# A change to a kernel

A Trainium2 kernel in Tile for eight cores. Each change is traced through the code before it is run; then its result is given, and at the end why.

## The inputs

From the reference program:

~~~python
kernel_name = 'mk_flamingo_gated_d1_seqx_r4_59e8da'
~~~

The reference program's inputs, by name, type and shape, before any split over the cores:

~~~text
x: bfloat16 [4, 512, 512]
fside_BxS2xS2_0: bfloat16 [4, 512, 512]
ctx_1024: bfloat16 [4, 512, 256]
g_xattn: bfloat16 [1]
g_ffn: bfloat16 [1]
L0_ffn_gate_w: bfloat16 [16, 512]
L0_ffn_w_gate: bfloat16 [16, 512, 352]
L0_ffn_w_up: bfloat16 [16, 512, 352]
L0_ffn_w_down: bfloat16 [16, 352, 512]
L0_ffn_ws_gate: bfloat16 [512, 704]
L0_ffn_ws_up: bfloat16 [512, 704]
L0_ffn_ws_down: bfloat16 [704, 512]
~~~

## The kernel

This version passes the check below. Parts that the changes do not touch are left out, as marked.

~~~python
import concourse.bass as bass
from concourse import mybir
from concourse.libnrt import ArmIdentity, get_dma_mask_from_physical
F32 = mybir.dt.float32
BF = mybir.dt.bfloat16
F16 = mybir.dt.float16
I32 = mybir.dt.int32
U32 = mybir.dt.uint32
U16 = mybir.dt.uint16
ALU = mybir.AluOpType
AF = mybir.ActivationFunctionType
AX = mybir.AxisListType
E = mybir.EngineType
GROUPS = [list(range(8))]
CORES = ("core_a", "core_b", "hbm")
PAIRS = ("core_a", "core_b")
EPS = 1e-6
LN_EPS = 1e-5
MAGIC = 1536.0
BIG = 2048.0
ROWS = 2304
MCH = [(0, 128), (128, 128), (256, 96)]
SCH = [(0, 128), (128, 128), (256, 128), (384, 128), (512, 128), (640, 64)]
def input_shard_spec():
    return {
        "x": (PAIRS, "hbm", None),
        "fside_BxS2xS2_0": (PAIRS, None, None),
        "ctx_1024": (PAIRS, None, None),
        "L0_ffn_w_gate": (CORES, None, None),
        "L0_ffn_w_up": (CORES, None, None),
        "L0_ffn_w_down": (CORES, None, None),
    }
def kernel(tc, ins, outs):
    nc = tc.nc
    V, S, G, T = nc.vector, nc.scalar, nc.gpsimd, nc.tensor
    x_in, w_in, dw_in = ins["x"], ins["fside_BxS2xS2_0"], ins["ctx_1024"]
    out = outs[0]
    phys = {ArmIdentity(k, n=128).logical: k for k in range(128)}
    def after(ins_, *events):
        for e in events:
            tc.add_manual_dep(
                ins_.ins, e.ins.name,
                mybir.DependencyInfo(mybir.DependencyClass.Sync, mybir.DependencyReason.DATA),
                reason="load order",
            )
        return ins_
# ... lines 47 to 53 left out
        tc.manual_schedule(engines={E.PE, E.Activation, E.DVE, E.Pool, E.SP}),
    ):
        def st(shape, dt=F32, name=None, pool=None, **k):
            return (pool or sp).tile(shape, dt, name=name, **k)
        def ps(shape, dt=F32):
            return pp.tile(shape, dt, name="ps", tag="ps")
        def fl(t):
            return t[:].rearrange("p a b -> p (a b)")
# ... lines 62 to 69 left out
        gw_sb = st([16, 512], BF, "gw_sb", wp)
        nc.sync.dma_start(out=gw_sb[:], in_=ins["L0_ffn_gate_w"][:, :])
        gx_sb = st([128, 2], BF, "gx_sb", wp)
        nc.sync.dma_start(out=gx_sb[:, 0:1], in_=ins["g_xattn"][:].rearrange("(o k) -> o k", o=1).broadcast_to([128, 1]))
        nc.sync.dma_start(out=gx_sb[:, 1:2], in_=ins["g_ffn"][:].rearrange("(o k) -> o k", o=1).broadcast_to([128, 1]))
        par = pid % 2
        spp = nc.sync.partition_id()
# ... lines 77 to 79 left out
        xg = nc.dram_tensor("xg", [2560, 514], U16)
        wt = nc.dram_tensor("wt", [2560, 16], F16)
        yp = nc.dram_tensor("yp", [ROWS, 512], BF)
        e255d = nc.dram_tensor("e255d", [16, 512], BF)
# ... lines 84 to 94 left out
        def table(f):
            S.activation(warm[:], lneps[:], f)
# ... lines 97 to 106 left out
        V.tensor_scalar(out=id32[:], in0=iota_f[:], scalar1=col[:], scalar2=None, op0=ALU.is_equal)
# ... lines 108 to 110 left out
        id16 = st([128, 128], F16, "id16", cp)
        S.copy(id16[:], id32[:])
        hot = fp.tile([128, 512], F32, name="hot")
        def heat(n, cols=512):
            for _ in range(n):
                T.matmul(hot[:, 0:cols], zero[:, 0:128], zero[:, 0:cols], start=True, stop=True)
# ... lines 117 to 122 left out
        with cc_ctx as cc:
            sems = cc.sems
            def send(i, dst, src, **kind):
                return cc.remote_dma_broadcast_einops(dst, src, remote_sem=sems[i], **kind)
            def bcast(i, dst, src, **kind):
                inc = send(i, dst, src, **kind)
                return cc.wait_inc(sems[i], inc, acquire=[dst])
            def stats(src, j, mv):
                b6 = rp.tile([128, 6], F32, name="b6")
                V.bn_stats(out=b6[:], in_=src)
                V.bn_aggr(out=mv[:, j], in_=b6[:])
            def rowbc(colt, n, b=None, lo=0):
                b = b or ps([128, n, 128])
                for c in range(n):
                    T.transpose(b[:, lo + c], colt[:, lo + c:lo + c + 1].broadcast_to([128, 128]), id32[:])
                return b
# ... lines 139 to 160 left out
            def iota_part(i):
                G.tensor_scalar(out=iotaL[:, 32 * i:32 * i + 32], in0=iota_i[:, 32 * i:32 * i + 32].unsqueeze(2).broadcast_to([128, 32, 16]), scalar1=-BIG, scalar2=None, op0=ALU.add)
# ... lines 163 to 197 left out
            def colmax_t(t, n):
                p = ps([128, n, 128], BF)
                for c in range(n):
                    T.transpose(p[:, c], t[:, c * 128:(c + 1) * 128], idb[:])
                return p
            def colmax(p, n, name):
                m = st([128, n], F32, name + "m")
                V.tensor_reduce(out=m[:], in_=p[:], axis=AX.X, op=ALU.max, apply_absolute_value=True)
                m1 = st([128, n], F32, name + "m1")
                V.tensor_scalar(out=m1[:], in0=m[:], scalar1=EPS, scalar2=None, op0=ALU.max)
                r = st([128, n], F32, name + "r")
                V.reciprocal(r[:], m1[:])
                return r
# ... lines 211 to 222 left out
            for o in range(2):
                for c in range(4):
                    T.transpose(dp[:, o, c * 128:(c + 1) * 128], dw_sb[:, c, o * 128:(o + 1) * 128], idb[:])
            S.copy(dwT[:], dp[:])
            x1 = st([128, 2, 512], F32, "x1")
            adw, qb = [x1[:, o].bitcast(BF).rearrange("p (a b) -> p a b", a=4) for o in range(2)]
            heat(6)
            cdm = st([128, 2], F32, "cdm")
            def cd_max(o):
                V.tensor_reduce(out=cdm[:, o:o + 1], in_=dwT[:, o], axis=AX.X, op=ALU.max, apply_absolute_value=True)
            wsg = st([128, 4, 704], BF, "wsg", wp)
            sg_in = ins["L0_ffn_ws_gate"].rearrange("(c p) i -> p c i", p=128)
            nc.sync.dma_start(out=wsg[:, 0:2], in_=sg_in[:, 0:2])
            after(nc.sync.dma_start(out=wsg[:, 2:4], in_=sg_in[:, 2:4]), got1)
            wsu = st([128, 4, 704], BF, "wsu", wp)
            nc.sync.dma_start(out=wsu[:], in_=ins["L0_ffn_ws_up"].rearrange("(c p) i -> p c i", p=128))
            wg, wu, wd = [], [], []
            def load_expert(k, got=None):
                a = st([128, 4, 352], BF, f"wg{k}", wp)
                ld = nc.sync.dma_start(out=a[:], in_=ins["L0_ffn_w_gate"][k].rearrange("(c p) i -> p c i", p=128))
                if got is not None:
                    after(ld, got)
                b = st([128, 4, 352], BF, f"wu{k}", wp)
                nc.sync.dma_start(out=b[:], in_=ins["L0_ffn_w_up"][k].rearrange("(c p) i -> p c i", p=128))
                c = st([128, 3, 512], BF, f"wd{k}", wp)
                nc.sync.dma_start(out=c[:, 0:2], in_=ins["L0_ffn_w_down"][k, 0:256].rearrange("(c p) h -> p c h", p=128))
                nc.sync.dma_start(out=c[0:96, 2], in_=ins["L0_ffn_w_down"][k, 256:352])
                wg.append(a); wu.append(b); wd.append(c)
            load_expert(0)
            def smooth(mx, n, wr, name):
                pm = mx
                q = st([128, n], F32, name + "q")
                V.scalar_tensor_tensor(out=q[:], in0=pm[:], scalar=EPS, in1=wr[:], op0=ALU.max, op1=ALU.mult)
                s = st([128, n], F32, name + "s")
                S.activation(s[:], q[:], AF.Sqrt)
                s2 = st([128, n], F32, name + "s2")
                V.tensor_scalar(out=s2[:], in0=s[:], scalar1=EPS, scalar2=None, op0=ALU.max)
                r = st([128, n], F32, name + "r")
                V.reciprocal(r[:], s2[:])
                return s2, r
# ... lines 263 to 271 left out
            def scales(rm, sc, inv):
                V.tensor_scalar(out=sc, in0=rm, scalar1=EPS, scalar2=1.0 / 127.0, op0=ALU.max, op1=ALU.mult)
                V.reciprocal(inv, sc)
            def rowmax(mag, row, acc, n):
                junk = rp.tile([128, n], BF, name=f"junk{n}")
                V.tensor_tensor_reduce(out=junk[:], in0=mag, in1=row, scale=1.0, scalar=0.0, op0=ALU.mult, op1=ALU.max, accum_out=acc)
            def quant(src, inv, nk, eng=None):
                q = rp.tile([128, nk * 128], F16, name=f"q{nk}{eng is V}")
                if eng is V:
                    V.tensor_scalar(out=q[:], in0=src, scalar1=inv, scalar2=MAGIC, op0=ALU.mult, op1=ALU.add)
                else:
                    S.activation(q[:], src, AF.Copy, scale=inv, bias=MAGIC)
                p = ps([128, nk, 128], F16)
                for k in range(nk):
                    T.transpose(p[:, k], q[:, k * 128:(k + 1) * 128], id16[:])
                return p
            def evac(eng, dst, p):
                if eng is S:
                    S.activation(dst, p[:], AF.Copy, bias=-MAGIC)
                else:
                    V.tensor_scalar(out=dst, in0=p[:], scalar1=-MAGIC, scalar2=None, op0=ALU.add)
# ... lines 293 to 306 left out
            def mine(t, i):
                return t[:, bass.ds(par + 2 * i, 1)].rearrange("p o d -> p (o d)")
            def w_max(i):
                rowmax(mine(aw, i), fl(sb), w1_(wm, i), 512)
            def x_max(j):
                rowmax(ax[:, j], fl(rb), w1_(xm, j), 512)
            def sc_(rm, sc):
                V.tensor_scalar(out=sc, in0=rm, scalar1=EPS, scalar2=1.0 / 127.0, op0=ALU.max, op1=ALU.mult)
            S.copy(sbS[:], fl(sb2))
            S.copy(rbS[:], fl(rb))
            G.tensor_tensor(out=ws[:, 1], in0=mine(w_sb, 1), in1=sbS[:], op=ALU.mult)
            G.tensor_tensor(out=xs[:, 0], in0=xn[:, 0], in1=rbS[:], op=ALU.mult)
# ... lines 319 to 348 left out
            heat(1)
            S.copy(xscb[:], fl(xscb_p))
            table(AF.Silu)
            tg = st([128, 2], F32, "tg", cp)
# ... lines 353 to 373 left out
            def hid(o, i):
                V.scalar_tensor_tensor(out=hs[:, o, i], in0=hp[o, i][:], scalar=w1_(scales_of(o), i), in1=xscb[:], op0=ALU.mult, op1=ALU.mult)
                if i == 0:
                    S.activation(sg[:, o], hs[:, o, 0], AF.Silu)
            def unit(o):
                V.tensor_tensor(out=aT[:, o], in0=sg[:, o], in1=hs[:, o, 1], op=ALU.mult)
            def unit_max(o):
                V.tensor_reduce(out=ama[:, o:o + 1], in_=aT[:, o], axis=AX.X, op=ALU.max, apply_absolute_value=True)
# ... lines 382 to 399 left out
            table(AF.Sqrt)
            S.copy(gwT[:], pg[:])
            S.copy(xT, pxT[:])
            tmp3 = st([128, 4, 16], F32, "tmp3")
            def split3(eng, src, pieces, n, last=None):
                t = tmp3[:, 0:n]
                eng.tensor_copy(pieces[:, :, 0], src[:])
                eng.tensor_tensor(out=t, in0=src[:], in1=pieces[:, :, 0], op=ALU.subtract)
                eng.tensor_copy(pieces[:, :, 1], t)
                (last or eng).tensor_tensor(out=pieces[:, :, 2], in0=t, in1=pieces[:, :, 1], op=ALU.subtract)
            def sum3(out_, p):
                V.tensor_reduce(out=out_[:], in_=p[:].rearrange("p a s e -> p a e s"), axis=AX.X, op=ALU.add)
# ... lines 412 to 419 left out
            wsd = st([128, 6, 512], BF, "wsd", wp)
            after(nc.sync.dma_start(out=wsd[:, 0:5], in_=ins["L0_ffn_ws_down"][0:640].rearrange("(c p) h -> p c h", p=128)), got2)
            nc.sync.dma_start(out=wsd[0:64, 5], in_=ins["L0_ffn_ws_down"][640:704])
            nc.sync.dma_start(out=xg[1024:1280].rearrange("(p j) d -> p (j d)", j=2), in_=zero[:, 0:1028].bitcast(U16))
            nc.sync.dma_start(out=wt[1024:1280].rearrange("(p j) d -> p (j d)", j=2), in_=zero[:, 0:32].bitcast(F16))
            yz = yp[:, :].rearrange("(q p j) d -> p q (j d)", p=128, j=2)
            def zero_rows(q0, q1):
                return nc.sync.dma_start(out=yz[:, q0:q1], in_=zero[:, 0:1024].unsqueeze(1).broadcast_to([128, q1 - q0, 1024]))
# ... lines 428 to 449 left out
            def ints(c):
                V.tensor_scalar(out=qb[:, c], in0=qd[:, c], scalar1=-MAGIC, scalar2=None, op0=ALU.add)
            def row_max(p, m):
                V.tensor_reduce(out=m, in_=p[:], axis=AX.X, op=ALU.max, apply_absolute_value=True)
            sp_ = rowbc(s3, 2)
            sp2 = rowbc(s3, 2)
            def ds_max(c):
                rowmax(adw[:, c], fl(sp_), dm[:, c:c + 1], 256)
            def sc_inv(c0, c1):
                sc_(dm[:, c0:c1], dsc[:, c0:c1])
                return lambda: V.reciprocal(dinv[:, c0:c1], dsc[:, c0:c1])
            V.tensor_scalar(out=asT[:, 0], in0=aT[:, 0], scalar1=r3[:, 0:1], scalar2=None, op0=ALU.mult)
            S.activation(asT[:, 1], aT[:, 1], AF.Copy, scale=r3[:, 1:2])
            S.copy(srow, fl(sp2))
            for c in range(3):
                G.tensor_tensor(out=wsn[:, c], in0=dw_sb[:, c], in1=srow, op=ALU.mult)
# ... lines 466 to 488 left out
            qs = [qd[:, c] for c in range(4)] + [rp.tile([128, 256], F16, name="qa") for c in range(2)]
            tq = [ps([128, 2, 256], F16) for c in range(3)]
            def quant_q(n, eng):
                src, inv_ = (wsn[:, n], dinv[:, n:n + 1]) if n < 4 else (pa_[n - 4][:], ainv[:, n - 4:n - 3])
                if eng is V:
                    V.tensor_scalar(out=qs[n], in0=src, scalar1=inv_, scalar2=MAGIC, op0=ALU.mult, op1=ALU.add)
                else:
                    S.activation(qs[n], src, AF.Copy, scale=inv_, bias=MAGIC)
            def turn_q(n):
                for k in range(2):
                    T.transpose(tq[n // 2][:, k, (n % 2) * 128:(n % 2) * 128 + 128], qs[n][:, k * 128:(k + 1) * 128], id16[:])
# ... lines 500 to 514 left out
            evac(S, dqT[:, :, 0:256], te0)
            S.copy(dscb[:], fl(dscb_p))
            gs3 = st([128, 4, 3, 16], BF, "gs3")
            gp = ps([128, 2, 3, 16])
# ... lines 519 to 548 left out
                for k in range(2):
                    T.matmul(y[:], aqT[:, k, j * 128:(j + 1) * 128], dqT[:, k], start=(k == 0), stop=(k == 1))
                yp_.append(y)
            hiT = st([128, 4, 256], BF, "hiT")
            o12 = st([128, 2, 2, 16], F32, "o12")
            own = st([128, 2, 16], F16, "own")
            lgm = st([128, 2, 18], F32, "lgm")
            lg = lgm[:, :, 0:16]
            z = st([128, 2], F32, "z")
            def centered(j, lo=0, hi=512):
                V.scalar_tensor_tensor(out=xcb[:, j, lo:hi], in0=t1[:, j, lo:hi], scalar=mean[:, j:j + 1], in1=x_sb[:, j, lo:hi], op0=ALU.subtract, op1=ALU.add)
            def mean_x1(j):
                V.tensor_scalar(out=mean[:, j:j + 1], in0=sum1[:, j:j + 1], scalar1=1.0 / 512.0, scalar2=mv[:, j, 0:1], op0=ALU.mult, op1=ALU.add)
            def gather_x(j, lo=0, hi=512):
                return send(3, xg[1280 * j:1280 * j + 1024, lo:hi].rearrange("(r p) d -> r p d", r=8), xcb[:, j, lo:hi].bitcast(U16), repeat="R p f -> S R p f", local_sem=sems[14])
            V.scalar_tensor_tensor(out=t1[:, 0], in0=yp_[0][:], scalar=asc[:, 0:1], in1=dscb[:], op0=ALU.mult, op1=ALU.mult, accum_out=sum1[:, 0:1])
            S.activation(t1[:, 1], yp_[1][:], AF.Copy, scale=asc[:, 1:2])
            lg2 = ps([128, 2, 3, 16])
            for j in range(2):
                for k in range(2):
                    T.matmul(lg2[:, j].rearrange("p s e -> p (s e)"), aqT[:, k, j * 128:(j + 1) * 128], gq3[:, k].rearrange("p s e -> p (s e)"), start=(k == 0), stop=(k == 1))
            heat(6)
            mean_x1(0)
            sum3(lg, lg2)
            centered(0, 0, 256)
            inc = gather_x(0, 0, 256)
            G.tensor_tensor(out=t1[:, 1], in0=t1[:, 1], in1=dscb[:], op=ALU.mult)
            for j in range(2):
                V.scalar_tensor_tensor(out=lg[:, j], in0=lg[:, j], scalar=asc[:, j:j + 1], in1=lgx[:, j], op0=ALU.mult, op1=ALU.add)
            for j in range(2):
                V.max(out=m8[:, j], in_=lg[:, j])
            for j in range(2):
                V.max_index(out=i8[:, j], in_max=m8[:, j], in_values=lg[:, j])
            for e in range(2):
                V.tensor_tensor(out=o12[:, e], in0=iota_f[:, 0:16].unsqueeze(1).broadcast_to([128, 2, 16]), in1=i8[:, :, e:e + 1].broadcast_to([128, 2, 16]), op=ALU.is_equal)
            V.tensor_tensor(out=own[:], in0=o12[:, 0], in1=o12[:, 1], op=ALU.add)
            bcast(2, m_all[:], fl(own), repeat="R p f -> S p R f")
            centered(0, 256, 512)
            inc += gather_x(0, 256, 512)
            S.activation(sq[:, 0, 0:256], xcb[:, 0, 0:256], AF.Square, accum_out=vhalf[:])
            S.activation(vbias[:], vhalf[:], AF.Identity, bias=lneps[:], scale=1.0 / 512.0)
            def row_scale(j, bias=lneps):
                S.activation(sd2[:, j:j + 1], var[:, j:j + 1], AF.Sqrt, bias=bias[:], scale=1.0 / 512.0)
                V.reciprocal(rs2[:, j], sd2[:, j:j + 1])
            def normed(j):
                S.activation(xb[:, j], xcb[:, j], AF.Copy, scale=rs2[:, j])
                p = ps([128, 4, 128], BF)
                for c in range(4):
                    T.transpose(p[:, c], xb[:, j, c * 128:(c + 1) * 128], idb[:])
                return p
            V.tensor_copy(lgm[:, :, 16:18], m8[:, :, 0:2])
            S.activation(sq[:, 1], t1[:, 1], AF.Copy, accum_out=sum1[:, 1:2])
            S.activation(sq[:, 0, 256:512], xcb[:, 0, 256:512], AF.Square, accum_out=var[:, 0:1])
            mean_x1(1)
            Mk = st([128, 2, 16], F16, "Mk")
            Mkf = fl(Mk)
            V.tensor_copy(Mk[:].rearrange("p k (r j) -> p k r j", j=2),
                          m_all[:].rearrange("p r (j e) -> p r j e", j=2)[:, :, :, bass.ds(pid * 2, 2)].rearrange("p r j k -> p k r j"))
            centered(1, 0, 256)
            inc += gather_x(1, 0, 256)
            heat(7)
            cnt = st([32, 1], F16, "cnt")
            ge = st([128, 2, 16], F32, "ge")
            lo = st([128, 2, 16], F16, "lo")
            R = st([128, 2, 16, 2], F16, "R")
            L = st([128, 2, 128, 16], F16, "L")
            idx = st([128, 2, 2], U32, "idx")
            row = st([128, 2, 2], U32, "row")
            spare = st([128, 2, 2], F32, "spare")
            xe = st([128, 2, 2, 514], U16, "xe")
            xw = st([128, 2, 2, 16], F16, "xw")
            pcnt = ps([32, 1])
            T.matmul(pcnt[:], Mkf, ones[:, 0:1], start=True, stop=True)
            pos = ps([128, 2, 16])
            T.matmul(fl(pos), utri[:], Mkf, start=True, stop=False)
            T.matmul(fl(pos), nbig[:], Mkf, start=False, stop=False)
            V.tensor_copy(cnt[:], pcnt[:])
            T.matmul(fl(pos), cnt[:].broadcast_to([32, 128]), ut32[:], start=False, stop=True)
            row_scale(0, vbias)
            centered(1, 256, 512)
            inc += gather_x(1, 256, 512)
            heat(2)
            V.tensor_scalar(out=ge[:], in0=pos[:], scalar1=128.0 - BIG, scalar2=None, op0=ALU.is_ge)
            V.scalar_tensor_tensor(out=lo[:], in0=ge[:], scalar=-128.0, in1=pos[:], op0=ALU.mult, op1=ALU.add)
            G.tensor_tensor(out=R[:, :, :, 1], in0=vc[:].unsqueeze(1).broadcast_to([128, 2, 16]), in1=ge[:], op=ALU.mult)
            G.tensor_tensor(out=R[:, :, :, 0], in0=vc[:].unsqueeze(1).broadcast_to([128, 2, 16]), in1=R[:, :, :, 1], op=ALU.subtract)
            pxb0 = normed(0)
            S.activation(sq[:, 1], xcb[:, 1], AF.Square, accum_out=var[:, 1:2])
            S.activation(sd2[:, 1:2], var[:, 1:2], AF.Sqrt, bias=lneps[:], scale=1.0 / 512.0)
            hc = S.copy(hiT[:, :, 0:128], pxb0[:])
            after(zero_rows(5, 7), hc)
            pi_ = ps([128, 2, 32, 2])
            pi = [pi_[:, k] for k in range(2)]
            def slots(k, i):
                V.tensor_tensor(out=L[:, k, :, i:i + 8], in0=iotaL[:, :, i:i + 8], in1=lo[:, k, i:i + 8].unsqueeze(1).broadcast_to([128, 128, 8]), op=ALU.is_equal)
            slots(0, 0)
            slots(0, 8)
            V.reciprocal(rs2[:, 1], sd2[:, 1:2])
            inc += send(3, xg[:, 512:514].rearrange("(j q) d -> j q d", j=2)[:, 0:1024].rearrange("j (r p) d -> r p j d", r=8), rs2[:].bitcast(U16), repeat="R p j f -> S R p j f", local_sem=sems[14])
            last_gather = [None]
            def locate(k, lo_=0, hi_=16):
                for i in range(lo_, hi_):
                    T.matmul(pi[k], L[:, k, :, i], R[:, k, i].unsqueeze(1).broadcast_to([128, 32, 2]), start=(i == 0), stop=(i == 15))
            def index(k):
                V.tensor_scalar(out=idx[:, k], in0=pi[k][:, 0], scalar1=1024.0, scalar2=None, op0=ALU.add)
            def rows(k):
                V.scalar_tensor_tensor(out=spare[:, k], in0=pi[k][:, 0], scalar=0.0, in1=dump[:], op0=ALU.is_equal, op1=ALU.mult)
                V.scalar_tensor_tensor(out=row[:, k], in0=pi[k][:, 0], scalar=1024.0, in1=spare[:, k], op0=ALU.add, op1=ALU.add)
            def gather(k, *hhs):
                for hh in hhs or (0, 1):
                    last_gather[0] = G.indirect_dma_start(out=xe[:, k, hh], out_offset=None, in_=xg[:, :],
                                         in_offset=bass.IndirectOffsetOnAxis(ap=idx[:, k, hh:hh + 1], axis=0))
            aS = st([128, 6, 256], BF, "aS")
            wvb = st([128, 2, 80], BF, "wvb")
            G.memset(wvb[:], 0.0)
            def up_mm(wt, xT, o, n, p=None):
                p = p if p is not None else ps([128, 256])
                for k in range(4):
                    T.matmul(p[0:n], wt[:, k, o:o + n], xT[:, k], start=(k == 0), stop=(k == 3))
                return p
            def up_act(dst, pgt, put, n):
                gs = rp.tile([128, 256], F32, name="gs")
                S.activation(gs[0:n], pgt[0:n], AF.Silu)
                V.tensor_tensor(out=dst, in0=gs[0:n], in1=put[0:n], op=ALU.mult)
            def up_half(wt, o, n, j, p):
                t = slice(j * 128, j * 128 + 128)
                for k in range(4):
                    T.matmul(p[0:n, t], wt[:, k, o:o + n], hiT[:, k, t], start=(k == 0), stop=(k == 3))
            def up_piece(wt_g, wt_u, xT, dst, o, n):
                up_act(dst, up_mm(wt_g, xT, o, n), up_mm(wt_u, xT, o, n), n)
            def shared(m):
                o, n = SCH[m]
                up_piece(wsg, wsu, hiT, aS[0:n, m], o, n)
            def weigh(k):
                for hh in (1, 0):
                    G.indirect_dma_start(out=xw[:, k, hh], out_offset=None, in_=wt[:, :],
                                         in_offset=bass.IndirectOffsetOnAxis(ap=idx[:, k, hh:hh + 1], axis=0))
            sh = [ps([128, 2, 256]) for m in range(2)]
            locate(0, 0, 8)
            locate(0, 8, 16)
            up_half(wsg, 0, 128, 0, sh[0][:, 0])
            up_half(wsu, 0, 128, 0, sh[0][:, 1])
            pxb1 = normed(1)
            slots(1, 0)
            index(0)
            slots(1, 8)
            V.tensor_copy(hiT[:, :, 128:256], pxb1[:])
            locate(1, 0, 8)
            up_half(wsg, 128, 128, 0, sh[1][:, 0])
            up_half(wsu, 128, 128, 0, sh[1][:, 1])
            locate(1, 8, 16)
            table(AF.Silu)
            V.tensor_scalar(out=hrs[:], in0=rs2[:, :, 0], scalar1=0.5, scalar2=None, op0=ALU.mult)
            V.scalar_tensor_tensor(out=nb[:], in0=m8[:, :, 0], scalar=-1.0, in1=hrs[:], op0=ALU.mult, op1=ALU.mult)
            index(1)
            for j in range(2):
                S.activation(th[:, j], lgm[:, j], AF.Tanh, bias=nb[:, j:j + 1], scale=hrs[:, j:j + 1])
            for m in range(2):
                up_half(wsg, 128 * m, 128, 1, sh[m][:, 0])
                up_half(wsu, 128 * m, 128, 1, sh[m][:, 1])
            cc.wait_inc(sems[3], inc, acquire=[xg[:, :]])
            gather(0)
            gather(1)
            after(zero_rows(7, 9), last_gather[0])
            rz = st([128, 2], F32, "rz")
            w12 = st([128, 2, 2, 16], F32, "w12")
            wown = st([128, 2, 16], F16, "wown")
            ew = st([128, 2, 2], F32, "ew")
            V.tensor_scalar(out=ex[:], in0=th[:], scalar1=-1.0, scalar2=1.0, op0=ALU.mult, op1=ALU.add)
            V.reciprocal(ex[:], ex[:])
            V.scalar_tensor_tensor(out=fl(ex), in0=fl(th), scalar=1.0, in1=fl(ex), op0=ALU.add, op1=ALU.mult)
            up_act(aS[:, 0], sh[0][:, 0], sh[0][:, 1], 128)
            V.tensor_reduce(out=z[:], in_=ex[:, :, 0:16], axis=AX.X, op=ALU.add)
            r00 = xe[:, 0, 0, 0:512].bitcast(BF)
            for h in range(2):
                V.tensor_scalar(out=r00[:, 256 * h:256 * h + 256], in0=r00[:, 256 * h:256 * h + 256], scalar1=xe[:, 0, 0, 512:514].bitcast(F32), scalar2=None, op0=ALU.mult)
            V.reciprocal(rz[:], z[:])
            V.tensor_tensor(out=ew[:], in0=ex[:, :, 16:18], in1=rz[:].unsqueeze(2).broadcast_to([128, 2, 2]), op=ALU.mult)
            for e in range(2):
                G.tensor_tensor(out=w12[:, e], in0=o12[:, e], in1=ew[:, :, e:e + 1].broadcast_to([128, 2, 16]), op=ALU.mult)
            G.tensor_tensor(out=wown[:], in0=w12[:, 0], in1=w12[:, 1], op=ALU.add)
            incw = send(15, wt[:, :].rearrange("(j q) d -> j q d", j=2)[:, 0:1024].rearrange("j (r p) d -> r p j d", r=8), wown[:], repeat="R p j f -> S R p j f")
            cc.wait_inc(sems[15], incw, acquire=[wt[:, :]])
            for k in range(2):
                weigh(k)
            sh += [ps([128, 2, 256])]
            up_mm(wsg, hiT, 256, 128, sh[2][:, 0])
            up_half(wsu, 256, 128, 1, sh[2][:, 1])
            xeT = st([128, 2, 4, 256], BF, "xeT")
            aE = st([128, 2, 3, 256], BF, "aE")
            eo = st([128, 2, 2, 512], BF, "eo")
            e255 = st([128, 2, 512], BF, "e255")
            wsl = st([128, 2, 2], F32, "wsl")
            def scale(k, hh):
                rows_ = xe[:, k, hh, 0:512].bitcast(BF)
                V.tensor_scalar(out=rows_, in0=rows_, scalar1=xe[:, k, hh, 512:514].bitcast(F32), scalar2=None, op0=ALU.mult)
            def turn(k, hh, eng):
                p = ps([128, 4, 128], BF)
                for c in range(4):
                    T.transpose(p[:, c], xe[:, k, hh, c * 128:(c + 1) * 128].bitcast(BF), idb[:])
                if eng is None:
                    V.tensor_copy(xeT[:, k, 0:2, hh * 128:(hh + 1) * 128], p[:, 0:2])
                    S.copy(xeT[:, k, 2:4, hh * 128:(hh + 1) * 128], p[:, 2:4])
                elif eng is S:
                    S.copy(xeT[:, k, :, hh * 128:(hh + 1) * 128], p[:])
                else:
                    V.tensor_copy(xeT[:, k, :, hh * 128:(hh + 1) * 128], p[:])
            def slot_w(k):
                V.tensor_copy(wsl[:, k], xw[:, k, :, bass.ds(pid * 2 + k, 1)])
            def gate_up(k, m):
                o, n = MCH[m]
                up_piece(wg[k], wu[k], xeT[:, k], aE[0:n, k, m], o, n)
            def down_e(k, hh):
                p = ps([128, 512])
                for m, (o, n) in enumerate(MCH):
                    T.matmul(p[:], aE[0:n, k, m, hh * 128:(hh + 1) * 128], wd[k][0:n, m], start=(m == 0), stop=(m == 2))
                if hh:
                    S.activation(eo[:, k, 1], p[:], AF.Copy, scale=wsl[:, k, 1:2])
                else:
                    V.tensor_scalar(out=eo[:, k, 0], in0=p[:], scalar1=wsl[:, k, 0:1], scalar2=None, op0=ALU.mult)
                return p
            def scatter(k):
                prev = None
                for hh in (1, 0):
                    sc = G.indirect_dma_start(out=yp[:, :], out_offset=bass.IndirectOffsetOnAxis(ap=row[:, k, hh:hh + 1], axis=0),
                                              in_=eo[:, k, hh], in_offset=None, **({"compute_op": ALU.add} if k == 1 else {}))
                    if prev is not None:
                        tc.declare_no_dep(sc.ins, prev.ins, reason="rows of one expert are distinct")
                    prev = sc
            def half_mm(p, w, o, n, hh, x=0):
                t = slice(hh * 128, hh * 128 + 128)
                for k in range(4):
                    T.matmul(p[0:n, t], w[:, k, o:o + n], xeT[:, x, k, t], start=(k == 0), stop=(k == 3))
            ep = [ps([128, 2, 256]) for m in range(2)]
            early = [(t[:, 0], t[:, 1]) for t in ep]
            p00 = [ps([128, 2, 128], BF) for h in range(2)]
            for h in range(2):
                for c in range(2 * h, 2 * h + 2):
                    T.transpose(p00[h][:, c - 2 * h], r00[:, c * 128:(c + 1) * 128], idb[:])
            up_half(wsu, 256, 128, 0, sh[2][:, 1])
            V.tensor_copy(xeT[:, 0, 0:2, 0:128], p00[0][:])
            S.copy(xeT[:, 0, 2:4, 0:128], p00[1][:])
            scale(0, 1)
            half_mm(early[0][0], wg[0], *MCH[0], 0)
            half_mm(early[0][1], wu[0], *MCH[0], 0)
            turn(0, 1, None)
            up_act(aS[:, 1], sh[1][:, 0], sh[1][:, 1], 128)
            half_mm(early[1][0], wg[0], *MCH[1], 0)
            half_mm(early[1][1], wu[0], *MCH[1], 0)
            for m in range(2):
                for p, w in zip(early[m], (wg[0], wu[0])):
                    half_mm(p, w, *MCH[m], 1)
                if m == 0:
                    scale(1, 0)
                up_act(aE[:, 0, m], *early[m], 128)
            scale(1, 1)
            gate_up(0, 2)
            turn(1, 0, S)
            turn(1, 1, V)
            slot_w(0)
            rows(0)
            pA = down_e(0, 1)
            down_e(0, 0)
            scatter(0)
            up_act(aS[:, 2], sh[2][:, 0], sh[2][:, 1], 128)
            rows(1)
            gate_up(1, 0)
            gate_up(1, 1)
            S.copy(e255[96:128, 0], pA[96:128])
            slot_w(1)
            pB = {(hh, c): ps([128, 256]) for hh in (1, 0) for c in range(2)}
            o2, n2 = MCH[2]
            g2, u2, s2b = ps([128, 256]), ps([128, 256]), st([128, 256], F32, "s2b")
            def part(hh, *ms):
                for m in ms:
                    o, n = MCH[m]
                    for c in range(2):
                        T.matmul(pB[hh, c][:], aE[0:n, 1, m, hh * 128:(hh + 1) * 128], wd[1][0:n, m, c * 256:(c + 1) * 256], start=(m == 0), stop=(m == 2))
            def act2(hh):
                t = slice(hh * 128, hh * 128 + 128)
                S.activation(s2b[0:n2, t], g2[0:n2, t], AF.Silu)
            def mul2(hh):
                t = slice(hh * 128, hh * 128 + 128)
                V.tensor_tensor(out=aE[0:n2, 1, 2, t], in0=s2b[0:n2, t], in1=u2[0:n2, t], op=ALU.mult)
            def scaled(hh):
                S.activation(eo[:, 1, hh, 0:256], pB[hh, 0][:], AF.Copy, scale=wsl[:, 1, hh:hh + 1])
                V.tensor_scalar(out=eo[:, 1, hh, 256:512], in0=pB[hh, 1][:], scalar1=wsl[:, 1, hh:hh + 1], scalar2=None, op0=ALU.mult)
            half_mm(g2, wg[1], o2, n2, 1, 1)
            half_mm(u2, wu[1], o2, n2, 1, 1)
            act2(1)
            mul2(1)
            part(1, 0, 1)
            half_mm(g2, wg[1], o2, n2, 0, 1)
            act2(0)
            part(1, 2)
            scaled(1)
            half_mm(u2, wu[1], o2, n2, 0, 1)
            mul2(0)
            V.memset(fold[:], 0.0)
            with nc.allow_low_precision("zeros and ones"):
                V.tensor_reduce(out=fold[:, 112:128], in_=id32[:].rearrange("k (r p) -> k p r", p=16), axis=AX.X, op=ALU.add)
            part(0, 0, 1, 2)
            scaled(0)
            for c in range(2):
                S.copy(e255[96:128, 1, c * 256:(c + 1) * 256], pB[1, c][96:128])
            scatter(1)
            Mm = st([128, 8, 32], F16, "Mm")
            V.tensor_tensor(out=Mm[:], in0=m_all[:], in1=prevm[:, bass.ds(pid * 8, 8)].unsqueeze(2).broadcast_to([128, 8, 32]), op=ALU.mult)
            ms = st([128, 16], F32, "ms")
            V.tensor_reduce(out=ms[:], in_=Mm[:].rearrange("p r (j e) -> p e r j", j=2), axis=AX.XY, op=ALU.add)
            msh = st([128, 16], F16, "msh")
            V.tensor_copy(msh[:], ms[:])
            for m in (3, 4):
                shared(m)
            V.tensor_tensor(out=x1[:, 1], in0=t1[:, 1], in1=x_sb[:, 1], op=ALU.add)
            shared(5)
            pe = ps([128, 2, 16])
            for j in range(2):
                T.matmul(pe[:, j], ones[:], msh[:], start=True, stop=False)
                if j == 1:
                    T.matmul(pe[:, j], ones[:], own[:, 0], start=False, stop=False)
                T.matmul(pe[:, j], utri[:], own[:, j], start=False, stop=True)
            V.scalar_tensor_tensor(out=wvb[:, :, 64:80], in0=pe[:], scalar=256.0, in1=wown[:], op0=ALU.is_ge, op1=ALU.mult)
            inc5 = send(5, e255d[:, :].rearrange("(r k) d -> r (k d)", k=2).unsqueeze(0), e255[127:128].rearrange("p k d -> p (k d)"), repeat="R p f -> S p R f")
            quarters = [(j, h) for j in range(2) for h in range(2)]
            G.tensor_tensor(out=x1[:, 0], in0=t1[:, 0], in1=x_sb[:, 0], op=ALU.add)
            inc6 = {}
            xsem = {(0, 0): 6, (0, 64): 7, (1, 0): 8, (1, 64): 9, (2, 0): 21, (2, 64): 22, (3, 0): 23, (3, 64): 24}
            def exchange(q, lo):
                j, h = quarters[q]
                src = yp[1280 * j:1280 * j + 1024, 256 * h:256 * h + 256].rearrange("(s b p) f -> s b p f", b=8, p=16)[:, lo // 16:lo // 16 + 4]
                inc6[q, lo] = send(xsem[q, lo], parts[q][:, lo // 16:lo // 16 + 4], src, rearrange="R S b p f -> S (R p) b f", local_sem=sems[14])
            for q in range(2):
                for lo in (0, 64):
                    exchange(q, lo)
            cc.wait_inc(sems[5], inc5, acquire=[e255d[:, :]])
            nc.sync.dma_start(out=wsd[64:80, 5], in_=e255d[:, :])
            fin = {}
            low = {}
            def down(q, ms=range(5)):
                j, h = quarters[q]
                cs = slice(256 * h, 256 * h + 256)
                if q not in fin:
                    fin[q] = ps([128, 256])
                for m in ms:
                    T.matmul(fin[q][:], aS[:, m, j * 128:(j + 1) * 128], wsd[:, m, cs], start=(m == 0), stop=False)
            def late(q):
                j, h = quarters[q]
                T.matmul(fin[q][:], aS[0:80, 5, j * 128:(j + 1) * 128], wsd[0:80, 5, 256 * h:256 * h + 256], start=False, stop=True)
            down(0)
            pv = ps([80, 2, 128], BF)
            for j in range(2):
                T.transpose(pv[:, j], wvb[:, j], idb[:])
            V.tensor_copy(aS[64:80, 5].rearrange("p (j t) -> p j t", j=2), pv[64:80])
            down(1)
            for q in range(2):
                late(q)
            def sums(q, lo):
                cc.wait_inc(sems[xsem[q, lo]], inc6[q, lo], acquire=[parts[q][:, lo // 16:lo // 16 + 4]])
                low[q, lo] = ps([128, 256])
                for b in range(lo // 16, lo // 16 + 4):
                    T.matmul(low[q, lo][:], fold[:, 112 - 16 * b:240 - 16 * b], parts[q][:, b], start=(b % 4 == 0), stop=(b % 4 == 3))
            def finish(q, lo):
                j, h = quarters[q]
                t = slice(lo, lo + 64)
                V.scalar_tensor_tensor(out=fin_all[q][t, 0], in0=low[q, lo][t], scalar=tg[t, 1:2], in1=x1[t, j, 256 * h:256 * h + 256], op0=ALU.mult, op1=ALU.add)
            def pieces(q, k, mask):
                if (q, k) == (1, 1) and bin(mask).count("1") == 8:
                    return [(64, 80), (80, 96), (96, 112), (112, 120), (120, 128)]
                return [(64 * k, 64 * k + 64)]
            def deliver(*qs):
                for arm in tc.SwitchCoreId([E.Pool, E.SP], n=128):
                    me = arm.logical % 8
                    base = arm.logical - me
                    dst0 = ArmIdentity(phys[base], n=128).pa
                    sent = 0
                    if qs[0] == 0 and not me:
                        for i in range(4):
                            exchange(2 + i // 2, 64 * (i % 2))
                    for q in qs:
                        j, h = quarters[q]
                        for k in range(2):
                            sem = sems[10 + q] if k == 0 else sems[16 + q]
                            half = slice(64 * k, 64 * k + 64)
                            if me:
                                mask = get_dma_mask_from_physical(arm.pa.phys, dst0.phys)
                                for lo, hi in pieces(q, k, mask):
                                    sent += bin(mask).count("1")
                                    cc.remote_dma(fin_all[q][lo:hi, me], fin_all[q][lo:hi, 0], remote_sem=sem, pid=dst0.pnc, routing_id=dst0.rid, dma_engine_mask=mask, local_sem=sems[20])
                                if q < 2:
                                    exchange(2 + q, 64 * k)
                            else:
                                masks = [get_dma_mask_from_physical(ArmIdentity(phys[base + i], n=128).pa.phys, arm.pa.phys) for i in range(1, 8)]
                                cc.wait_inc(sem, sum(bin(m).count("1") * len(pieces(q, k, m)) for m in masks), acquire=[fin_all[q][half]])
                                nc.sync.dma_start(out=out[:].rearrange("b (r j p) d -> j p (b r) d", r=2, j=2)[j, half, :, 256 * h:256 * h + 256], in_=fin_all[q][half])
                    if me:
                        cc.wait_inc(sems[20], sent, acquire_for_writing=[fin_all[q][:] for q in qs], block_collective=qs[-1] == 3)
            def join(q):
                j, h = quarters[q]
                x = x1[:, j, 256 * h:256 * h + 256]
                V.scalar_tensor_tensor(out=x, in0=fin[q][:], scalar=tg[:, 1:2], in1=x, op0=ALU.mult, op1=ALU.add)
            join(0)
            sums(0, 0)
            finish(0, 0)
            sums(0, 64)
            finish(0, 64)
            join(1)
            down(2, range(2))
            sums(1, 0)
            finish(1, 0)
            down(2, (2,))
            sums(1, 64)
            finish(1, 64)
            deliver(0, 1)
            down(2, (3, 4))
            late(2)
            join(2)
            sums(2, 0)
            finish(2, 0)
            down(3, range(3))
            sums(2, 64)
            finish(2, 64)
            down(3, (3, 4))
            late(3)
            join(3)
            for lo in (0, 64):
                sums(3, lo)
                finish(3, lo)
            deliver(2, 3)
            cc.wait_inc(sems[14], 13 * G.remote_dma_broadcast_local_sem_inc, acquire_for_writing=[yp[:, :], xcb[:], rs2[:]], block_collective=True)
~~~

## The check

Each version is built for the chip and then run in the instruction-level simulator with its race detector on. The run must end, and the outputs must be finite and agree with the reference within bounds. A version can fail by a data race, a semaphore race, a deadlock, NaN or inf, wrong values, a read of memory that it has not written, or a refusal by the build. The simulator fills memory that was never written with NaN and refuses most reads of bytes that still belong to an earlier tile. Tile gives a tile its slot at its first write; tiles of one tag take their slots in the order in which the code first writes them, while other ready work may be reordered; a deadlock over slots is found when the kernel is built. The race detector takes semaphore waits and drains, with what follows from them, as order. Queue order serves between TensorE's matmuls and transposes, except in the row-tile case below; on another engine it does not order a compute instruction's write after an earlier compute instruction's read, whatever the distance. It also counts as data races, when nothing orders them, two engines on one PSUM bank and 32-partition quadrant, reads included; two matmuls from different row tiles of one tiling mode into one bank and quadrant; and two Pool instructions in which different Q7 cores both read or both write the same 16 partitions, the cores being counted from each operand's start partition. A wait on an engine's compute instruction covers its earlier compute instructions. Most reads of SBUF or PSUM bytes last written under another tensor's name are refused, padding included.

## Change 1, to the kernel above

~~~diff
--- before.py
+++ after.py
@@ -747,8 +747,9 @@
                 for c in range(4):
                     T.transpose(p[:, c], xe[:, k, hh, c * 128:(c + 1) * 128].bitcast(BF), idb[:])
                 if eng is None:
-                    V.tensor_copy(xeT[:, k, 0:2, hh * 128:(hh + 1) * 128], p[:, 0:2])
-                    S.copy(xeT[:, k, 2:4, hh * 128:(hh + 1) * 128], p[:, 2:4])
+                    a = V.tensor_copy(xeT[:, k, 0:2, hh * 128:(hh + 1) * 128], p[:, 0:2])
+                    b = S.copy(xeT[:, k, 2:4, hh * 128:(hh + 1) * 128], p[:, 2:4])
+                    tc.declare_no_dep(b.ins, a.ins, reason="different columns")
                 elif eng is S:
                     S.copy(xeT[:, k, :, hh * 128:(hh + 1) * 128], p[:])
                 else:
@@ -786,8 +787,9 @@
                 for c in range(2 * h, 2 * h + 2):
                     T.transpose(p00[h][:, c - 2 * h], r00[:, c * 128:(c + 1) * 128], idb[:])
             up_half(wsu, 256, 128, 0, sh[2][:, 1])
-            V.tensor_copy(xeT[:, 0, 0:2, 0:128], p00[0][:])
-            S.copy(xeT[:, 0, 2:4, 0:128], p00[1][:])
+            a = V.tensor_copy(xeT[:, 0, 0:2, 0:128], p00[0][:])
+            b = S.copy(xeT[:, 0, 2:4, 0:128], p00[1][:])
+            tc.declare_no_dep(b.ins, a.ins, reason="different columns")
             scale(0, 1)
             half_mm(early[0][0], wg[0], *MCH[0], 0)
             half_mm(early[0][1], wu[0], *MCH[0], 0)
~~~

### Trace

1. Hunks, in order.
 - Hunk 1, in `turn`, branch `eng is None`: names the two evacuation copies `a` (VectorE) and `b` (ScalarE) and calls `tc.declare_no_dep(b.ins, a.ins, ...)`. Touched: PSUM tile `p` (tag `ps`) and SBUF `xeT[:, k, 0:4, ...]`.
 - Hunk 2, inline copies of `p00`: the same naming and declaration. Touched: `p00[0]`, `p00[1]`, `xeT[:, 0, 0:4, 0:128]`.
 - No shape, index, tag, semaphore number or tile is altered. Only the edge from `a` to `b` is affected.

2. Which calls reach hunk 1? The calls are `turn(0, 1, None)`, `turn(1, 0, S)` and `turn(1, 1, V)`. Only the first takes the `None` branch, so there is one trip: k=0, hh=1, columns 128:256 of `xeT`.

3. SBUF side of hunk 1. `a` writes `xeT[:, 0, 0:2, 128:256]`. Per partition, in elements from the start of k=0, chunk c is 256 wide, so the runs are 128..255 and 384..511. `b` writes `xeT[:, 0, 2:4, 128:256]`, runs 640..767 and 896..1023. They are disjoint, so the stated reason "different columns" is true of the destination.

4. PSUM side of hunk 1. `p = ps([128, 4, 128], BF)` holds 4 x 128 x 2 = 1024 bytes per partition. PSUM tiles are padded to one bank of 2 KiB, so all of `p` lies in a single bank. `a` reads `p[:, 0:2]`, bytes 0..511, on partitions 0..127. `b` reads `p[:, 2:4]`, bytes 512..1023, on the same partitions. The bytes are disjoint, but the bank and all four quadrants are shared. The Trainium skill's PSUM page says that ScalarE and VectorE reads in one bank and quadrant collide, even at disjoint columns, with reads against reads included. Tile orders any two engines on one bank within a tensor, so before the change `b` waited for `a` through that edge. The declaration names exactly this pair.

5. Does something else order `b` after `a`? The chain before them is `scale(0, 1)` on VectorE writing `xe[:, 0, 1]`, then four `T.transpose` into `p`, then the two copies.
 - `a` waits on the last transpose, and so does `b`. A wait on TensorE carries over `scale(0, 1)`, which precedes `a` on the VectorE queue. It does not carry over `a` itself, because `a` comes after those transposes.
 - Between `scale(0, 1)` and `b`, the ScalarE queue has only `S.copy(xeT[:, 0, 2:4, 0:128], p00[1][:])` before it, which hangs on earlier transposes.
 - `half_mm(early[0][0], ...)` and its partner read columns 0:128 and are issued before the transposes of `turn`, so they cannot wait on `a`.

6. Could the order run the other way, with `a` after `b`? `a` is written first, and its inputs come from TensorE. The VectorE instruction before it is `scale(0, 1)`. No printed line makes `a` wait on ScalarE's `b`. The next joint point is `up_act(aS[:, 1], sh[1][:, 0], sh[1][:, 1], 128)`: its `S.activation` follows `b` and its VectorE multiply follows `a`. Both come later, so neither separates the pair.

7. Do the later readers stay ordered? `half_mm(p, w, *MCH[m], 1)` reads `xeT[:, 0, k, 128:256]` for k=0..3, so TensorE depends on `a` for k=0,1 and on `b` for k=2,3. Those edges are not named and remain. The `ps` slot release depends on all accessors, so `p` is not reused early. The damage is confined to the pair itself.

8. Hunk 2. `p00 = [ps([128, 2, 128], BF) for h in range(2)]` makes two tiles. Each is padded to its own bank, and two live tiles never share one. `a` reads `p00[0]` and `b` reads `p00[1]`, so the banks differ. The destinations are `xeT[:, 0, 0:2, 0:128]` (runs 0..127, 256..383) and `xeT[:, 0, 2:4, 0:128]` (512..639, 768..895), which are disjoint. Nothing shared needed the edge here, so this hunk is harmless.

9. Is the call itself legal? `scatter` already uses `tc.declare_no_dep(sc.ins, prev.ins, reason=...)`, with the later instruction first, after both are traced. The new calls have the same form. `a` and `b` are locals of `turn` in hunk 1. At kernel level in hunk 2 they are bound, but `load_expert` has its own `a` and `b`, and `b` in `rowbc` is local too. No name is captured wrongly.

10. Weighing. The one fault is in hunk 1: the VectorE read of `p[:, 0:2]` and the ScalarE read of `p[:, 2:4]`, in one bank and the same quadrants, are released by the same transposes, and the edge between them has been declared away. No semaphore path replaces it on any schedule. The check counts this as a data race, reads included. The forecast is a PSUM bank conflict at `turn(0, 1, None)`. The remaining doubt is whether the builder keeps a bank edge despite the declaration.

Verdict before the run: it fails with a data race (chance of passing: 8 in 100).

### Result

The version failed with a data race.

~~~text
concourse.bass_interp.WorkerRaceCondition: Worker process crashed during simulation: 1 (exit code 1), 2 (exit code 1), 3 (exit code 1), 4 (exit code 1), 5 (exit code 1), 6 (exit code 1), 7 (exit code 1), 8 (exit code 1)
Worker 1 raised bass_rust.PsumBankConflict: PSUM bank conflict (core 0): Activation READ(ps_1181) and the earlier DVE READ(ps_1181) both use PSUM bank 0, partitions 0-31, and nothing orders them: the earlier instruction is DVE instruction #139 and engine Activation is only synchronized with DVE instructions through #138. Two engines may not access one 2048-byte PSUM bank within the same 32-partition quadrant at the same time, reads included and whether or not their bytes overlap (here partitions 0-127 on DVE and 0-127 on Activation): the bank is one single-ported RAM per partition and the hard [cut]
Prior Instruction I-1186 : DVE TensorCopy wait:S[PE_88]>=288 out=[dt.bfloat16@xeT_1153_set+128:[[2048, 128], [256, 2], [1, 128]]] in=[dt.bfloat16@ps_1181_set:[[512, 128], [1, 256]]]  update:S[DVE_88]++1 layer=timed_kernel
Current Instruction I-1187 : ACT TensorCopy wait:S[PE_88]>=288 out=[dt.bfloat16@xeT_1153_set+640:[[2048, 128], [256, 2], [1, 128]]] in=[dt.bfloat16@ps_1181_set+256:[[512, 128], [1, 256]]]  update:S[Activation_88]++1 layer=timed_kernel
Prior Instruction Traceback:
File "kernel.py", line 796, in kernel
turn(0, 1, None)
File "kernel.py", line 750, in turn
a = V.tensor_copy(xeT[:, k, 0:2, hh * 128:(hh + 1) * 128], p[:, 0:2])
~~~

## Why change 1 failed

Another version passed the same check. Against the failing version:

~~~diff
--- before.py
+++ after.py
@@ -746,11 +746,7 @@
                 p = ps([128, 4, 128], BF)
                 for c in range(4):
                     T.transpose(p[:, c], xe[:, k, hh, c * 128:(c + 1) * 128].bitcast(BF), idb[:])
-                if eng is None:
-                    a = V.tensor_copy(xeT[:, k, 0:2, hh * 128:(hh + 1) * 128], p[:, 0:2])
-                    b = S.copy(xeT[:, k, 2:4, hh * 128:(hh + 1) * 128], p[:, 2:4])
-                    tc.declare_no_dep(b.ins, a.ins, reason="different columns")
-                elif eng is S:
+                if eng is S:
                     S.copy(xeT[:, k, :, hh * 128:(hh + 1) * 128], p[:])
                 else:
                     V.tensor_copy(xeT[:, k, :, hh * 128:(hh + 1) * 128], p[:])
@@ -793,7 +789,7 @@
             scale(0, 1)
             half_mm(early[0][0], wg[0], *MCH[0], 0)
             half_mm(early[0][1], wu[0], *MCH[0], 0)
-            turn(0, 1, None)
+            turn(0, 1, V)
             up_act(aS[:, 1], sh[1][:, 0], sh[1][:, 1], 128)
             half_mm(early[1][0], wg[0], *MCH[1], 0)
             half_mm(early[1][1], wu[0], *MCH[1], 0)
~~~

In `turn(0, 1, None)`, `p = ps([128, 4, 128], BF)` takes 4 x 128 x 2 = 1024 bytes per partition, so one PSUM bank. `a = V.tensor_copy(..., p[:, 0:2])` reads its first 512 bytes and `b = S.copy(..., p[:, 2:4])` the next 512, on all 128 partitions. Both instructions wait only for `S[PE_88]>=288`. `tc.declare_no_dep(b.ins, a.ins, ...)` removed the edge that had made the second copy wait for the first. The message shows the result: ScalarE is synchronized with VectorE through #138, and `a` is #139. The deciding rule stands in the message and on the skill's PSUM page: two engines may not use one bank within a 32-partition quadrant at once, reads and disjoint bytes included.

In the kernel before the change, Tile's same-bank ordering within a tensor protected the same two lines.

The repair drops the `eng is None` branch and calls `turn(0, 1, V)`, so VectorE alone reads `p`. That cures the conflict by removing the second reader. The hazard is real on the chip: the page reports ScalarE reads against VectorE reads raising `PSUM_COLLISION`, with mostly wrong data, where the two streams overlap.

The trace in hindsight. The forecast was right, by the right cause. Step 4 decided it by placing both halves of `p` in one bank; step 5 closed it by finding no other order, which the message confirms with VectorE known only through #138.

Step 5 is false in one place: "the ScalarE queue has only `S.copy(xeT[:, 0, 2:4, 0:128], p00[1][:])` before it". The step speaks of the stretch between `scale(0, 1)` and `b`, but that copy is written before `scale(0, 1)`, so ScalarE has nothing in that stretch. The copy and everything earlier on the ScalarE queue precede `a`, so the finding stands.

The result settles step 10's doubt: the declaration did remove the bank edge. Step 8's finding that the `p00` copies use separate banks is borne out: the repair leaves their declaration in place, and it passed.

To carry over. When a dependency between a VectorE and a ScalarE access is declared away, check that the two use different PSUM banks or quadrants, since disjoint columns of one tile do not make the order needless.
